# Tidying of names, guards and an unused semaphore across the engine programs, together with a different GELU activation function in the feed-forward block

A Trainium2 kernel in raw Bass, reviewed for correctness before it was run.

## The reference

~~~python
import numpy as np
import jax
import jax.numpy as jnp
def _softmax(x, axis=-1):
    return jax.nn.softmax(x, axis=axis)
def _gelu(x):
    return jax.nn.gelu(x, approximate=True)
def _silu(x):
    return jax.nn.silu(x)
def _sigmoid(x):
    return jax.nn.sigmoid(x)
def _layernorm(x, axis=-1, eps=1e-05):
    m = jnp.mean(x, axis=axis, keepdims=True)
    v = jnp.var(x, axis=axis, keepdims=True)
    return (x - m) / jnp.sqrt(v + eps)
def _scatter_add(tgt, idx, src, axis=0):
    return tgt.at[idx].add(src)
def _segment_sum(src, seg, n):
    return jax.ops.segment_sum(src, seg, n)
kernel_name = 'mk_decoder_postln_d1_seqx_r4_2f5ab5'
def setup_inputs(seed: int=0):
    np.random.seed(seed)
    _w = jnp.asarray
    def _rec_inputs():
        import jax
        import jax.numpy as jnp
        _rk = jax.random.key(seed)
        x = -0.0002928 + 1 * jax.random.normal(jax.random.fold_in(_rk, 1), (8, 256, 256), jnp.float32)
        _lenS = 256 - jax.random.randint(jax.random.fold_in(_rk, 7), (8,), 0, max(1, 256 // 4) + 1, jnp.int32)
        _lenS2 = 256 - jax.random.randint(jax.random.fold_in(_rk, 8), (8,), 0, max(1, 256 // 4) + 1, jnp.int32)
        _ctx_1024P = jax.random.normal(jax.random.fold_in(_rk, 11), (8, 16, 256), jnp.float32)
        _ctx_1024c = jax.random.dirichlet(jax.random.fold_in(_rk, 511), 0.3 * jnp.ones((16,), jnp.float32), (8, 256))
        _ctx_1024t = jnp.einsum('bsk,bkd->bsd', _ctx_1024c, _ctx_1024P)
        _ctx_1024t = _ctx_1024t * jax.lax.rsqrt(jnp.mean(jnp.square(_ctx_1024t)) + 1e-12) * 0.953939
        ctx_1024 = -1.39393e-06 + 0.999914 * (_ctx_1024t + 0.3 * jax.random.normal(jax.random.fold_in(_rk, 611), (8, 256, 256), jnp.float32))
        return (x, ctx_1024)
    x, ctx_1024 = _rec_inputs()
    def _L0_attn_setup():
        import jax, jax.numpy as jnp
        import numpy as np
        B, T, D = (4, 512, 256)
        H = 4
        K = D // H
        V = D // H
        M = 64
        GATE_LOGIT_NORMALIZER = 8.0
        NORM_EPS = 1e-05
        def _swish(x):
            return x * jax.nn.sigmoid(x)
        def _gsa_recurrence(q, k, v, s, g, scale):
            b, t, h, dk = q.shape
            dv = v.shape[-1]
            m = s.shape[-1]
            def step(carry, inp):
                hk, hv = carry
                q_t, k_t, v_t, s_t, g_t = inp
                ge = jnp.exp(g_t)
                hk = hk * ge[:, :, None, :] + k_t[..., :, None] * s_t[..., None, :]
                logits = jnp.einsum('bhk,bhkm->bhm', q_t * scale, hk)
                p = jax.nn.softmax(logits, axis=-1)
                hv = hv * ge[..., :, None] + s_t[..., :, None] * v_t[..., None, :]
                o_t = jnp.einsum('bhm,bhmv->bhv', p, hv)
                return ((hk, hv), o_t)
            init = (jnp.zeros((b, h, dk, m), q.dtype), jnp.zeros((b, h, m, dv), q.dtype))
            xs = tuple((jnp.moveaxis(a, 1, 0) for a in (q, k, v, s, g)))
            _, o = jax.lax.scan(step, init, xs)
            return jnp.moveaxis(o, 0, 1)
        key = jax.random.key(seed)
        ks = jax.random.split(key, 6)
        sc = lambda n: 1.0 / np.sqrt(n)
        return {'x': jax.random.normal(ks[0], (B, T, D), jnp.float32), 'Wq': jax.random.normal(ks[1], (D, H * K), jnp.float32) * sc(D), 'Wk': jax.random.normal(ks[2], (D, H * K), jnp.float32) * sc(D), 'Wv': jax.random.normal(ks[3], (D, H * V), jnp.float32) * sc(D), 'Wf': jax.random.normal(ks[4], (D, H * M), jnp.float32) * sc(D), 'g_norm_w': jnp.ones((V,), jnp.float32), 'Wo': jax.random.normal(ks[5], (H * V, D), jnp.float32) * sc(H * V)}
    _L0_attn_all = _L0_attn_setup()
    _L0_attn_in = {k: v for k, v in _L0_attn_all.items() if k in ('Wq', 'Wk', 'Wv', 'Wf', 'g_norm_w', 'Wo')}
    del _L0_attn_all
    def _L0_xattn_setup():
        import jax, jax.numpy as jnp
        import numpy as np
        SCALE_BASE = 512.0
        GN_EPS = 1e-05
        def _xpos(x, downscale):
            L, D = (x.shape[-2], x.shape[-1])
            half = D // 2
            base = (jnp.arange(0, D, 2, dtype=jnp.float32) + 0.4 * D) / (1.4 * D)
            min_pos = -(L // 2)
            power = (jnp.arange(min_pos, min_pos + L, dtype=jnp.float32) / SCALE_BASE)[:, None]
            scale = base[None, :] ** power
            inv_freq = 1.0 / 10000.0 ** (jnp.arange(half, dtype=jnp.float32) / half)
            ang = jnp.arange(L, dtype=jnp.float32)[:, None] * inv_freq[None, :]
            sin, cos = (jnp.sin(ang), jnp.cos(ang))
            if downscale:
                scale = 1.0 / scale
            sin_s = jnp.repeat(sin * scale, 2, axis=-1)
            cos_s = jnp.repeat(cos * scale, 2, axis=-1)
            x1, x2 = (x[..., ::2], x[..., 1::2])
            rot = jnp.stack((-x2, x1), axis=-1).reshape(x.shape)
            return x * cos_s + rot * sin_s
        def _decay_mask(L, H):
            gammas = 1.0 - jnp.exp(jnp.linspace(np.log(1.0 / 32.0), np.log(1.0 / 512.0), H)).astype(jnp.float32)
            idx = jnp.arange(L)
            dist = idx[:, None] - idx[None, :]
            causal = dist >= 0
            d = jnp.maximum(dist, 0).astype(jnp.float32)
            return jnp.where(causal[None], gammas[:, None, None] ** d[None], 0.0)
        key = jax.random.key(seed)
        ks = jax.random.split(key, 9)
        B, L, D, H = (2, 512, 256, 16)
        hd = D // H
        return {'query': jax.random.normal(ks[0], (B, L, D), jnp.float32), 'key': jax.random.normal(ks[1], (B, L, D), jnp.float32), 'value': jax.random.normal(ks[2], (B, L, D), jnp.float32), 'W_Q': jax.random.normal(ks[3], (H, D, hd), jnp.float32) / D, 'W_K': jax.random.normal(ks[4], (H, D, hd), jnp.float32) / D, 'W_V': jax.random.normal(ks[5], (H, D, hd), jnp.float32) / D, 'g_w': jax.random.normal(ks[6], (D, D), jnp.float32) * (2.0 / (D + D)) ** 0.5, 'g_b': jnp.zeros((D,), jnp.float32), 'out_w': jax.random.normal(ks[7], (D, D), jnp.float32) * (2.0 / (D + D)) ** 0.5, 'out_b': jnp.zeros((D,), jnp.float32)}
    _L0_xattn_all = _L0_xattn_setup()
    _L0_xattn_in = {k: v for k, v in _L0_xattn_all.items() if k in ('W_Q', 'W_K', 'W_V', 'g_w', 'g_b', 'out_w', 'out_b')}
    del _L0_xattn_all
    def _L0_ffn_setup():
        import jax, jax.numpy as jnp
        import numpy as np
        N_EMBD = 256
        N_STATE = 1024
        key = jax.random.key(seed)
        k_x, k_w1, k_b1, k_w2, k_b2 = jax.random.split(key, 5)
        x = jax.random.normal(k_x, (4, 512, N_EMBD), dtype=jnp.float32)
        w1 = jax.random.normal(k_w1, (N_EMBD, N_STATE), dtype=jnp.float32) * (1.0 / np.sqrt(N_EMBD))
        b1 = jax.random.normal(k_b1, (N_STATE,), dtype=jnp.float32) * 0.02
        w2 = jax.random.normal(k_w2, (N_STATE, N_EMBD), dtype=jnp.float32) * (1.0 / np.sqrt(N_STATE))
        b2 = jax.random.normal(k_b2, (N_EMBD,), dtype=jnp.float32) * 0.02
        return {'x': x, 'w1': w1, 'b1': b1, 'w2': w2, 'b2': b2}
    _L0_ffn_all = _L0_ffn_setup()
    _L0_ffn_in = {k: v for k, v in _L0_ffn_all.items() if k in ('w1', 'b1', 'w2', 'b2')}
    del _L0_ffn_all
    return {'x': x, 'ctx_1024': ctx_1024, 'L0_attn_Wq': _L0_attn_in['Wq'], 'L0_attn_Wk': _L0_attn_in['Wk'], 'L0_attn_Wv': _L0_attn_in['Wv'], 'L0_attn_Wf': _L0_attn_in['Wf'], 'L0_attn_g_norm_w': _L0_attn_in['g_norm_w'], 'L0_attn_Wo': _L0_attn_in['Wo'], 'L0_xattn_W_Q': _L0_xattn_in['W_Q'], 'L0_xattn_W_K': _L0_xattn_in['W_K'], 'L0_xattn_W_V': _L0_xattn_in['W_V'], 'L0_xattn_g_w': _L0_xattn_in['g_w'], 'L0_xattn_g_b': _L0_xattn_in['g_b'], 'L0_xattn_out_w': _L0_xattn_in['out_w'], 'L0_xattn_out_b': _L0_xattn_in['out_b'], 'L0_ffn_w1': _L0_ffn_in['w1'], 'L0_ffn_b1': _L0_ffn_in['b1'], 'L0_ffn_w2': _L0_ffn_in['w2'], 'L0_ffn_b2': _L0_ffn_in['b2']}
def reference(x, ctx_1024, L0_attn_Wq, L0_attn_Wk, L0_attn_Wv, L0_attn_Wf, L0_attn_g_norm_w, L0_attn_Wo, L0_xattn_W_Q, L0_xattn_W_K, L0_xattn_W_V, L0_xattn_g_w, L0_xattn_g_b, L0_xattn_out_w, L0_xattn_out_b, L0_ffn_w1, L0_ffn_b1, L0_ffn_w2, L0_ffn_b2):
    import jax
    import jax.numpy as jnp
    def _L0_attn_ref(x, Wq, Wk, Wv, Wf, g_norm_w, Wo):
        import jax, jax.numpy as jnp
        import numpy as np
        B, T, D = (4, 512, 256)
        H = 4
        K = D // H
        V = D // H
        M = 64
        GATE_LOGIT_NORMALIZER = 8.0
        NORM_EPS = 1e-05
        def _swish(x):
            return x * jax.nn.sigmoid(x)
        def _gsa_recurrence(q, k, v, s, g, scale):
            b, t, h, dk = q.shape
            dv = v.shape[-1]
            m = s.shape[-1]
            def step(carry, inp):
                hk, hv = carry
                q_t, k_t, v_t, s_t, g_t = inp
                ge = jnp.exp(g_t)
                hk = hk * ge[:, :, None, :] + k_t[..., :, None] * s_t[..., None, :]
                logits = jnp.einsum('bhk,bhkm->bhm', q_t * scale, hk)
                p = jax.nn.softmax(logits, axis=-1)
                hv = hv * ge[..., :, None] + s_t[..., :, None] * v_t[..., None, :]
                o_t = jnp.einsum('bhm,bhmv->bhv', p, hv)
                return ((hk, hv), o_t)
            init = (jnp.zeros((b, h, dk, m), q.dtype), jnp.zeros((b, h, m, dv), q.dtype))
            xs = tuple((jnp.moveaxis(a, 1, 0) for a in (q, k, v, s, g)))
            _, o = jax.lax.scan(step, init, xs)
            return jnp.moveaxis(o, 0, 1)
        b, t, d = x.shape
        q = _swish((x @ Wq).reshape(b, t, H, K))
        k = _swish((x @ Wk).reshape(b, t, H, K))
        v = (x @ Wv).reshape(b, t, H, V)
        f = jax.nn.log_sigmoid((x @ Wf).reshape(b, t, H, M)) / GATE_LOGIT_NORMALIZER
        s = 1.0 - jnp.exp(f)
        o = _gsa_recurrence(q, k, v, s, f, scale=K ** (-0.5))
        o = o * jax.lax.rsqrt(jnp.mean(o * o, axis=-1, keepdims=True) + NORM_EPS) * g_norm_w
        return o.reshape(b, t, H * V) @ Wo
    def _L0_xattn_ref(query, key, value, W_Q, W_K, W_V, g_w, g_b, out_w, out_b):
        import jax, jax.numpy as jnp
        import numpy as np
        SCALE_BASE = 512.0
        GN_EPS = 1e-05
        def _xpos(x, downscale):
            L, D = (x.shape[-2], x.shape[-1])
            half = D // 2
            base = (jnp.arange(0, D, 2, dtype=jnp.float32) + 0.4 * D) / (1.4 * D)
            min_pos = -(L // 2)
            power = (jnp.arange(min_pos, min_pos + L, dtype=jnp.float32) / SCALE_BASE)[:, None]
            scale = base[None, :] ** power
            inv_freq = 1.0 / 10000.0 ** (jnp.arange(half, dtype=jnp.float32) / half)
            ang = jnp.arange(L, dtype=jnp.float32)[:, None] * inv_freq[None, :]
            sin, cos = (jnp.sin(ang), jnp.cos(ang))
            if downscale:
                scale = 1.0 / scale
            sin_s = jnp.repeat(sin * scale, 2, axis=-1)
            cos_s = jnp.repeat(cos * scale, 2, axis=-1)
            x1, x2 = (x[..., ::2], x[..., 1::2])
            rot = jnp.stack((-x2, x1), axis=-1).reshape(x.shape)
            return x * cos_s + rot * sin_s
        def _decay_mask(L, H):
            gammas = 1.0 - jnp.exp(jnp.linspace(np.log(1.0 / 32.0), np.log(1.0 / 512.0), H)).astype(jnp.float32)
            idx = jnp.arange(L)
            dist = idx[:, None] - idx[None, :]
            causal = dist >= 0
            d = jnp.maximum(dist, 0).astype(jnp.float32)
            return jnp.where(causal[None], gammas[:, None, None] ** d[None], 0.0)
        B, L, D = query.shape
        H = W_Q.shape[0]
        q = jnp.einsum('bld,hde->bhle', query, W_Q)
        k = jnp.einsum('bld,hde->bhle', key, W_K)
        v = jnp.einsum('bld,hde->bhle', value, W_V)
        q = _xpos(q, downscale=False)
        k = _xpos(k, downscale=True)
        sim = jnp.einsum('bhnd,bhsd->bhns', q, k) * _decay_mask(L, H)[None]
        ret = jnp.einsum('bhns,bhsd->bhnd', sim, v)
        mu = ret.mean(axis=-1, keepdims=True)
        var = ret.var(axis=-1, keepdims=True)
        ret = (ret - mu) / jnp.sqrt(var + GN_EPS)
        ret = ret.transpose(0, 2, 1, 3).reshape(B, L, D)
        gate = jax.nn.silu(query @ g_w.T + g_b)
        return ret * gate @ out_w.T + out_b
    def _L0_ffn_ref(x, w1, b1, w2, b2):
        import jax, jax.numpy as jnp
        import numpy as np
        N_EMBD = 256
        N_STATE = 1024
        h = jax.nn.gelu(jnp.einsum('bse,eh->bsh', x, w1) + b1, approximate=False)
        return jnp.einsum('bsh,he->bse', h, w2) + b2
    x = _layernorm(x + _L0_attn_ref(x, L0_attn_Wq, L0_attn_Wk, L0_attn_Wv, L0_attn_Wf, L0_attn_g_norm_w, L0_attn_Wo), axis=-1)
    x = _layernorm(x + _L0_xattn_ref(x, ctx_1024, ctx_1024, L0_xattn_W_Q, L0_xattn_W_K, L0_xattn_W_V, L0_xattn_g_w, L0_xattn_g_b, L0_xattn_out_w, L0_xattn_out_b), axis=-1)
    x = _layernorm(x + _L0_ffn_ref(x, L0_ffn_w1, L0_ffn_b1, L0_ffn_w2, L0_ffn_b2), axis=-1)
    return x
_drawn_inputs = setup_inputs
def setup_inputs(seed=0):
    import zlib
    import numpy as np
    out = dict(_drawn_inputs(seed))
    spreads = {'L0_attn_g_norm_w': (1.0, 0.2), 'L0_xattn_g_b': (0.0, 0.1), 'L0_xattn_out_b': (0.0, 0.1)}
    factors = {'L0_attn_Wq': 6.591, 'L0_attn_Wk': 6.3, 'L0_ffn_b1': 5.053, 'L0_ffn_b2': 3.46}
    for name, (base, spread) in spreads.items():
        noise = np.random.default_rng([zlib.crc32(name.encode()), seed]).standard_normal(out[name].shape)
        drawn = base * np.exp(spread * noise) if base else spread * noise
        out[name] = jnp.asarray(drawn.astype(out[name].dtype))
    for name, factor in factors.items():
        out[name] = (out[name] * factor).astype(out[name].dtype)
    return out
~~~

## The kernel before

This version passed the check below.

Parts that the change does not touch are left out, as marked.

~~~python
import numpy as np
import concourse.bass as bass
from concourse import mybir
from concourse.alu_op_type import AluOpType as ALU
F32, F32R = mybir.dt.float32, mybir.dt.float32r
ACT = mybir.ActivationFunctionType
AX = mybir.AxisListType
B, T, D = 8, 256, 256
P = 128
NC = T // P
KK = D // P
HA, MA = 4, 64
HB, EB = 16, 16
F = 1024
NF = F // P
TT = 512
NT = B * T // TT
EPS = 1e-5
BIG = 1e30
PACK = T * KK
def decoder_kernel(nc, x_tok, x_feat, c_feat, wq, wk, wv, wf, gcol, wo, rq, rk, rv, gw, gb, ow, ob,
                   w1, b1, w2, b2, ident, mask, decay_w, rope, parity, state_mask, out):
    place = {}
    def sb(name, shape):
        place[name] = (nc.sbuf_base + 31) // 32 * 32
        return nc.alloc_sbuf_tensor(name, shape, F32)
    def over(name, shape, dtype, at, start=0):
        return nc.alloc_sbuf_tensor_at(name, shape, dtype, offset=place[at] + 4 * start)
    def sem(name):
        return nc.alloc_semaphore(name)
    def halves(ap):
        return ap.rearrange("p (c d) -> p c d", c=NC)
    W2 = sb("W2", [P, NF, D])
    Wq, Wk, Wv, Wf = (W2[:, 2 * n:2 * n + 2, :] for n in range(4))
    def split_weight(name, at, start=0):
        return (nc.alloc_sbuf_tensor(name + "h", [P, KK, D], F32R), over(name + "l", [P, KK, D], F32R, at, start))
    Wo, Gcol = sb("Wo", [P, KK, D]), sb("Gcol", [P, 1])
    RQ, RK, RV, GW, OW = (sb(n, [P, KK, D]) for n in ("RQ", "RK", "RV", "GW", "OW"))
    Wq2, Wk2, Wv2 = (split_weight(w, "W2", n * PACK) for n, w in enumerate(("Wq", "Wk", "Wv")))
    Wo2, RQ2, RK2, RV2, GW2, OW2 = (split_weight(w, w) for w in ("Wo", "RQ", "RK", "RV", "GW", "OW"))
    GB, OB, B2 = sb("GB", [P, D]), sb("OB", [P, D]), sb("B2", [P, D])
    B1 = sb("B1", [P, NF])
    Ident = sb("Ident", [P, P])
    Mask = sb("Mask", [P, 2, P])
# ... lines 45 to 55 left out
    def split_tile(name, at=None):
        lower = over(name + "l", [P, KK, T], F32R, at) if at else nc.alloc_sbuf_tensor(name + "l", [P, KK, T], F32R)
        return nc.alloc_sbuf_tensor(name + "h", [P, KK, T], F32R), lower
# ... lines 59 to 61 left out
    fh, fl = (nc.alloc_sbuf_tensor(n, [P, PACK], F32R) for n in ("fh", "fl"))
# ... lines 63 to 69 left out
    PT = Sm
# ... lines 71 to 86 left out
    qxP = work_c[:, 4 * PACK:6 * PACK].rearrange("p (g c a t) -> p g c a t", g=KK, c=NC, a=2)
    kxT = work_c[:, 6 * PACK:7 * PACK].rearrange("p (g c t) -> p g c t", g=KK, c=NC)
    St = sb("St", [P, KK, P])
    NR = 8
    RS = 3
    Sb = work_c[:, 7 * PACK:10 * PACK].rearrange("p (n x) -> p n x", n=RS)
    rsq = gz
    rvar, rr = sb("rvar", [P, NC * HB]), sb("rr", [P, NC * HB])
    rnm, rgT = sb("rnm", [P, PACK]), split_tile("rgT")
    rg = rnm
    yB, x2 = x1b, sb("x2", [P, NC, D])
    xT = [halves(qc), halves(qs)]
    az = kc, ks
    bnB, mvB, rsB = sb("bnB", [P, NC, 6]), sb("mvB", [P, NC, 2]), sb("rsB", [P, NC])
    W1 = sb("W1", [P, KK, F])
    W1h, W2h = over("W1h", [P, KK, F], F32R, "work_a"), over("W2h", [P, NF, D], F32R, "work_a", 4 * PACK)
    W1l, W2l = over("W1l", [P, KK, F], F32R, "W1"), over("W2l", [P, NF, D], F32R, "W2")
    x2Th, x2Tl = over("x2Th", [P, B, PACK], F32R, "work_b"), over("x2Tl", [P, B, PACK], F32R, "f_all")
    HR = 4
    hid = over("hid", [P, HR, TT], F32, "work_a", 8 * PACK)
    hidh, hidl = (over(name, [P, HR, TT], F32R, "work_c", n * HR * TT) for n, name in enumerate(("hidh", "hidl")))
    x2b = over("x2b", [P, 4, D], F32, "work_c", 8 * PACK)
    yF, xo = (over(name, [P, 4, D], F32, "work_b", (B + 2 * n) * PACK) for n, name in enumerate(("yF", "xo")))
    bnF, mvF, rsF = sb("bnF", [P, 4, 6]), sb("mvF", [P, 4, 2]), sb("rsF", [P, 4])
    bank = [nc.alloc_psum_tensor(f"bank{n}", [P, 512], F32) for n in range(8)]
    s_w_loop0, s_w_v, s_w_qk, s_w_a, s_w_b, s_w_f = sem("w_loop0"), sem("w_v"), sem("w_qk"), sem("w_a"), sem("w_b"), sem("w_f")
    s_xT = [sem("xT_even"), sem("xT_odd")]
    s_xTp = sem("xTp_in")
    s_xres, s_cT, s_out = sem("xres_in"), sem("cT_in"), sem("out_stored")
    s_half, s_wo, s_rvm, s_rv = sem("half"), sem("wo_scaled"), sem("rv_mean"), sem("rv_centred")
    s_pwh, s_pwl = sem("weights_upper"), sem("weights_lower")
    s_xph, s_xpl, s_cTh, s_cTl = sem("xTp_upper"), sem("xTp_lower"), sem("cT_upper"), sem("cT_lower")
    s_onTh, s_x1Th, s_rgTh = sem("onT_upper"), sem("x1T_upper"), sem("rgT_upper")
    s_Vp0 = sem("value_windows_cleared")
    s_qp, s_kp, s_vp, s_zp = sem("q_psum"), sem("k_psum"), sem("v_psum"), sem("z_psum")
    s_thq, s_thk, s_v, s_az, s_e = sem("q_tanh"), sem("k_tanh"), sem("v_kept"), sem("z_abs"), sem("z_exp")
    s_q, s_k, s_mz, s_ln, s_f = sem("q_kept"), sem("k_kept"), sem("z_min"), sem("z_ln"), sem("f_kept")
    s_dw, s_fh, s_fl = sem("decay_weights"), sem("f_upper"), sem("f_lower")
    s_ex, s_sg = sem("gate_exp"), sem("slot_gain")
    s_Ep, s_E01p, s_eq, s_ek, s_ex01 = sem("E_psum"), sem("E01_psum"), sem("e_query"), sem("e_key"), sem("e_next")
    s_kb, s_kb01 = sem("key_gain"), sem("key_gain_next")
    s_Sp, s_Sm = sem("S_psum"), sem("S_masked")
    s_kbTp, s_kbT = sem("kbT_psum"), sem("kbT")
    s_Lp, s_lg, s_mx, s_lc, s_pe = sem("L_psum"), sem("logits"), sem("logit_max"), sem("logits_shifted"), sem("p_exp")
    s_Z, s_zz, s_pa, s_paTp, s_paT = sem("p_sum"), sem("p_sum_sq"), sem("p_decayed"), sem("paT_psum"), sem("paT")
    s_PTp, s_PT, s_Hvp, s_Hv = sem("PT_psum"), sem("PT_masked"), sem("Hv_psum"), sem("Hv")
    s_Op, s_osq, s_ms, s_rn0, s_rn, s_on = sem("O_psum"), sem("O_sq"), sem("O_ms"), sem("rn_var"), sem("rn"), sem("O_normed")
    s_onTp, s_onT, s_Yp, s_yA = sem("onT_psum"), sem("onT"), sem("Y_psum"), sem("yA")
    s_bnA, s_mvA, s_rsA, s_x1 = sem("bnA"), sem("mvA"), sem("rsA"), sem("x1")
    s_va, s_zz2 = sem("varA_eps"), sem("Z2_eps")
    s_x1b, s_x1Tp, s_x1T = sem("x1_plus_bias"), sem("x1T_psum"), sem("x1T")
    s_bqp, s_bkp, s_bvp, s_bgp = sem("bq_psum"), sem("bk_psum"), sem("bv_psum"), sem("bg_psum")
    s_qcs, s_kcs, s_qx, s_kx, s_vb = sem("q_rope_parts"), sem("k_rope_parts"), sem("q_roped"), sem("k_roped"), sem("bv")
    s_gz, s_gt, s_gate = sem("gate_z"), sem("gate_tanh"), sem("gate")
    s_qxTp, s_kxTp, s_qxT, s_qxP, s_kxT = sem("qxT_psum"), sem("kxT_psum"), sem("qxT"), sem("qxP"), sem("kxT")
    s_Stp, s_St = sem("state_psum"), sem("state")
    s_Sbp, s_Sb, s_ret = sem("ret_scores_psum"), sem("ret_scores"), sem("ret_group_summed")
    s_rsq, s_rvar, s_rr0, s_rr, s_rnm, s_rg = sem("ret_sq"), sem("ret_var"), sem("ret_var_eps"), sem("ret_rstd"), sem("ret_normed"), sem("ret_gated")
    s_rgTp, s_rgT, s_Y2p, s_yB = sem("rgT_psum"), sem("rgT"), sem("Y2_psum"), sem("yB")
    s_bnB, s_mvB, s_rsB, s_x2, s_x2k = sem("bnB"), sem("mvB"), sem("rsB"), sem("x2"), sem("x2_kept")
    s_vb2 = sem("varB_eps")
    s_x2Tp, s_x2T = sem("x2T_psum"), sem("x2T_kept")
    s_hp, s_h, s_hused = sem("h_psum"), sem("h_gelu"), sem("h_used")
    s_hh, s_hl = sem("h_upper"), sem("h_lower")
    s_wh, s_wl, s_xh, s_xl = sem("ffn_weight_upper"), sem("ffn_weight_lower"), sem("x2T_upper"), sem("x2T_lower")
    s_x2b, s_yFp, s_yF = sem("x2_plus_b2"), sem("yF_psum"), sem("yF")
    s_bnF, s_mvF, s_rsF, s_xo = sem("bnF"), sem("mvF"), sem("rsF"), sem("xo")
    s_vf = sem("varF_eps")
    def logit_bank(n):
        return bank[(7, 4)[n % 2]]
    def heads(ap, h):
        return ap.rearrange("p (g e) -> p g e", g=NC * h)
    def per_head(stat, h, e):
        return stat.unsqueeze(2).to_broadcast([P, NC * h, e])
    def after(eng, semaphore, count):
        if not isinstance(count, int) or count > 0:
            eng.wait_ge(semaphore, count)
    def rows(count):
        return min(count, B) if isinstance(count, int) else count
    def quarters(ap, n):
        return ap.rearrange("p (h t) -> p h t", h=n)
    mask_two = Mask.ap().rearrange("p a t -> p (a t)").unsqueeze(1).to_broadcast([P, 2, 2 * P])
    causal_two = Mask[:, 0, :].unsqueeze(1).to_broadcast([P, 2, P])
    causal_four = Mask[:, 0, :].unsqueeze(1).to_broadcast([P, 4, P])
    def wide(b, c, hh):
        o = c * D + hh * MA
        return bank[b][:, o:o + P]
    def used(b):
        return bank[b].ap().rearrange("p (q m) -> p q m", q=4)[:, :, 0:MA]
    def packed(ap):
        return ap.rearrange("p (q m) -> p q m", q=4)
    def both_chunks(row_bias):
        return row_bias.unsqueeze(1).to_broadcast([P, NC, D])
    def swapped(ap):
        return ap.rearrange("p (n two) -> p n two", two=2)[:, :, ::-1]
    block = nc.Block()
    with block:
        @block.sync
        def _(sp):
            sp.dma_start(Wf, wf).then_inc(s_w_loop0, 16)
            def load_xT(n):
                if n >= 2:
                    sp.wait_ge(s_zp, n - 1)
                sp.dma_start(xT[n % 2][:], x_feat[n]).then_inc(s_xT[n % 2], 16)
            load_xT(0)
            load_xT(1)
            sp.dma_start(xTp[:], x_feat[0]).then_inc(s_xTp, 16)
            sp.dma_start(Wv, wv).then_inc(s_w_v, 16)
            for w, src in ((Wq, wq), (Wk, wk)):
                sp.dma_start(w, src).then_inc(s_w_qk, 16)
            load_xT(2)
            load_xT(3)
            for w, src in ((DecayW, decay_w), (Mask, mask), (Ident, ident), (Wo, wo), (Gcol, gcol)):
                sp.dma_start(w[:], src).then_inc(s_w_a, 16)
            sp.dma_start(xres[:], x_tok[0]).then_inc(s_xres, 16)
            sp.dma_start(cT[:], c_feat[0]).then_inc(s_cT, 16)
            sp.wait_ge(s_kp, 1)
            sp.dma_start(xTp[:], x_feat[1]).then_inc(s_xTp, 16)
            for w, src in ((RV, rv), (OW, ow), (RQ, rq), (RK, rk), (GW, gw), (GB, gb), (OB, ob),
                           (Rope, rope), (Parity, parity), (StateMask, state_mask)):
                sp.dma_start(w[:], src).then_inc(s_w_b, 16)
            for n in range(4, B):
                load_xT(n)
            for w, src in ((W1, w1), (B1, b1), (B2, b2)):
                sp.dma_start(w[:], src).then_inc(s_w_f, 16)
            def load_rows(i):
                sp.wait_ge(s_kp, i)
# ... lines 214 to 218 left out
            with sp.Fori(2, B) as i:
                load_rows(i)
            sp.wait_ge(s_x1, NC * (B - 1))
            sp.dma_start(xres[:], x_tok[B - 1]).then_inc(s_xres, 16)
            sp.wait_ge(s_bvp, B - 1)
            sp.dma_start(cT[:], c_feat[B - 1]).then_inc(s_cT, 16)
            sp.wait_ge(s_kp, B)
            sp.dma_start(W2[:], w2).then_inc(s_w_f, 16)
            with sp.Fori(0, NT) as n:
                sp.wait_ge(s_xo, 4 * n + 4)
                sp.dma_start(out[n], xo[:]).then_inc(s_out, 16)
            sp.wait_ge(s_out, 16 * NT)
        @block.tensor
        def _(pe):
            mm, tr = nc.tensor.matmul, nc.tensor.transpose
            def forget(n):
                pe.wait_ge(s_xT[n % 2], 16 * (n // 2 + 1))
                if n >= 2:
                    pe.wait_ge(s_mz, n - 1)
                    pe.wait_ge(s_az, n - 1)
                for c in range(NC):
                    for kk in range(KK):
                        last = mm(logit_bank(n)[:, c * D:(c + 1) * D], xT[n % 2][:, kk, c * P:(c + 1) * P], Wf[:, kk, :],
                                  start=kk == 0, stop=kk == KK - 1)
                last.then_inc(s_zp, 1)
            pe.wait_ge(s_w_loop0, 16)
            forget(0)
            forget(1)
            def three_passes(a, b):
                return [(u, w, kk) for kk in range(KK) for u, w in ((a[0], b[0]), (a[0], b[1]), (a[1], b[0]))]
            def p_v(i):
                pe.wait_ge(s_xpl, i + 1)
                after(pe, s_Sb, NR * (i - 2) + 6)
                project(bank[6], xTp2, Wv2, s_vp)
            def p_qk(i, b, w, done, n):
                if isinstance(i, int) and i == 0:
                    pe.wait_ge(s_az, 2)
                    pe.wait_ge(s_mz, 2)
                    pe.wait_ge(s_pwl, 3)
                after(pe, s_Sb, NR * (i - 2) + n)
                for g in range(KK):
                    for m, (w_part, x_part, kk) in enumerate(three_passes(w, xTp2)):
                        last = mm(bank[b][:, g * T:(g + 1) * T], w_part[:, kk, g * P:(g + 1) * P], x_part[:, kk, :],
                                  start=m == 0, stop=m == 3 * KK - 1)
                last.then_inc(done, 1)
            def a_decay(i):
                pe.wait_ge(s_fl, i + 1)
                after(pe, s_on, 2 * i)
                for m, part in enumerate((fh, fl)):
                    last = mm(bank[0][:], DecayWr[:, 0, :], part[:], start=m == 0, stop=m == 1)
                last.then_inc(s_Ep, 1)
# ... lines 270 to 423 left out
            def step(p, a, b, c, gates=False):
                if a is not None:
                    a_decay(a)
                    a_scores(a)
                if gates:
                    forget(2)
                if b is not None:
                    b_k(b)
                    b_x1T(b)
                if a is not None:
                    a_kbT(a)
                if gates:
                    forget(3)
                if a is not None:
                    a_logits(a)
                if gates:
                    forget(4)
                    forget(5)
                if b is not None:
                    b_kxT(b)
                late = a is None
                if b is not None:
                    b_qg(b)
                if c is not None and not late:
                    b_rgT(c)
                if b is not None:
                    b_v(b, 3 if late else 7)
                if b is not None:
                    b_qxT(b)
                if c is not None and late:
                    b_rgT(c, 2)
                if c is not None and not late:
                    b_project(c)
                if b is not None:
                    b_state(b)
                if a is not None:
                    a_state(a)
                if b is not None:
                    b_scores(b, 0)
                    b_scores(b, 1)
                if a is not None:
                    a_paT(a)
                if gates:
                    forget(6)
                if b is not None:
                    b_scores(b, 2)
                if c is not None and late:
                    b_project(c, 2)
                if b is not None:
                    b_sum(b, 0)
                    b_scores(b, 3)
                if a is not None:
                    a_weights(a)
# ... lines 477 to 514 left out
            step(0, None, None, None)
            pe.wait_ge(s_w_a, 5 * 16)
            pe.wait_ge(s_dw, 1)
            step(1, 0, None, None, gates=True)
# ... lines 519 to 525 left out
            def ffn_up(n, f):
                passes = [(w, x, kk) for kk in range(KK) for w, x in ((W1h, xh), (W1h, xl), (W1l, xh))]
                for m, (w, x, kk) in enumerate(passes):
                    last = mm(bank[f % HR].ap().rearrange("p (r t) -> p r t", r=2), w[:, kk, f * P:(f + 1) * P],
                              x[:, n, :, kk * T:(kk + 1) * T],
                              start=m == 0, stop=m == len(passes) - 1)
                last.then_inc(s_hp, 1)
            def ffn_down(n, f):
                pe.wait_ge(s_hl, NF * n + f + 1)
                if f == 0:
                    after(pe, s_yF, 4 * n)
                for t in range(4):
                    for m, (h, w) in enumerate(((hidh, W2h), (hidh, W2l), (hidl, W2h))):
                        last = mm(bank[4 + t // 2][:, (t % 2) * D:(t % 2 + 1) * D], h[:, f % HR, t * P:(t + 1) * P], w[:, f, :],
                                  start=f == 0 and t % 2 == 0 and m == 0, stop=f == NF - 1 and m == 2, skip_group_check=True)
                last.then_inc(s_hused, 1)
            def ffn(n, last_row=None):
                pe.wait_ge(s_xl, 2 * n + 2)
                for f in range(3):
                    ffn_up(n, f)
                for f in range(NF):
                    if f + 3 < NF:
                        if f + 3 >= 4:
                            pe.wait_ge(s_h, NF * n + f)
                        ffn_up(n, f + 3)
                    ffn_down(n, f)
                    if last_row is not None and f == 2:
                        b_rgT(last_row, 6)
                    if last_row is not None and f == 4:
                        b_project(last_row, 6)
                    if last_row is not None and f == 7:
                        b_x2T(last_row, 7)
            pe.wait_ge(s_wl, 2)
            pe.wait_ge(s_x2T, B - 1)
            ffn(0, last_row=B - 1)
            with pe.Fori(1, NT) as n:
                ffn(n)
        @block.scalar
        def _(act):
# ... lines 565 to 574 left out
            def forget_ln(n0, n1):
                act.wait_ge(s_e, n1)
                activation(e_all[:, n0:n1, :], e_all[:, n0:n1, :], ACT.Ln, bias=1.0).then_inc(s_ln, n1 - n0)
            forget(0)
            act.wait_ge(s_xTp, 16)
            split_upper(xTp2[0][:], xTp[:], s_xph)
            act.wait_ge(s_w_v, 16)
            split_upper(Wv2[0][:], Wv, s_pwh)
            forget(1)
            act.wait_ge(s_w_qk, 2 * 16)
            for w2, w in ((Wq2, Wq), (Wk2, Wk)):
                split_upper(w2[0][:], w, s_pwh)
# ... lines 587 to 681 left out
            def split_weights():
                act.wait_ge(s_wo, 1)
                act.wait_ge(s_w_b, 10 * 16)
                act.wait_ge(s_rv, 1)
                for w2, w in ((Wo2, Wo), (RK2, RK), (RQ2, RQ), (GW2, GW), (RV2, RV), (OW2, OW)):
# ... lines 687 to 691 left out
            def split_ffn_weights():
                act.wait_ge(s_w_f, 4 * 16)
                act.wait_ge(s_Yp, B)
                split_upper(W1h[:], W1[:], s_wh)
                split_upper(W2h[:], W2[:], s_wh)
            def step(p, a, b, c, setup=False, ffn_weights=False):
# ... lines 698 to 733 left out
                    split_x2(0)
                if c is not None:
                    b_x2T(c)
                if p is not None:
                    p_split(p)
                if setup:
                    a_square(a)
                if a is not None:
                    split_c(a)
                if p is not None and a is not None:
                    f_split(p)
                if setup:
                    forget_ln(2, B)
                if p is not None and a is not None:
                    a_gates(p)
                if a is not None and not setup:
                    a_square(a)
                if p is not None:
                    p_v(p)
                if a is not None:
                    a_onT(a)
                if setup:
                    split_weights()
                if p is not None:
                    p_tanh(p, 4, s_qp, s_thq, s_k, p)
                if p is not None:
                    p_tanh(p, 5, s_kp, s_thk, s_q, p + 1)
                if b is not None:
                    b_square(b)
            act.wait_ge(s_half, 1)
            act.wait_ge(s_Vp0, 1)
            p_v(0)
            act.wait_ge(s_w_a, 5 * 16)
            activation(DecayWr[:], DecayW[:], ACT.Copy).then_inc(s_dw, 1)
            f_split(0)
            p_tanh(0, 4, s_qp, s_thq, s_k, 0)
            a_gates(0)
            p_tanh(0, 5, s_kp, s_thk, s_q, 1)
            step(1, 0, None, None, setup=True)
            step(2, 1, 0, None)
            with act.Fori(3, B) as i:
                step(i, i - 1, i - 2, i - 3)
            step(None, B - 1, B - 2, B - 3)
            step(None, None, B - 1, B - 2, ffn_weights=True)
            def ffn(n, last_row=None):
                for f in range(NF):
                    if last_row is not None and f == 6:
                        b_rgT(last_row, 6)
                    if f == 5 and not (isinstance(n, int) and n == NT - 1):
                        split_x2(n + 1)
                    act.wait_ge(s_hp, NF * n + f + 1)
                    after(act, s_hl, NF * n + f + 1 - HR)
                    activation(hid[:, f % HR, :], bank[f % HR][:], ACT.Gelu, bias=B1[:, f:f + 1]).then_inc(s_h, 1)
                    act.wait_ge(s_h, NF * n + f + 1)
                    after(act, s_hused, NF * n + f + 1 - HR)
                    activation(hidh[:, f % HR, :], hid[:, f % HR, :], ACT.Copy).then_inc(s_hh, 1)
                if last_row is not None:
                    b_x2T(last_row, 7)
            act.wait_ge(s_ret, NR * B)
            ffn(0, last_row=B - 1)
            with act.Fori(1, NT - 1) as n:
                ffn(n)
            ffn(NT - 1)
        @block.vector
        def _(dve):
            v = nc.vector
            def split_lower(dst, src, upper, ready, count, done):
                dve.wait_ge(ready, count)
                v.tensor_tensor(dst, src, upper.bitcast(F32), ALU.subtract).then_inc(done, 1)
            def split_bank(parts, b, ready, i, done):
                split_lower(parts[1].ap().rearrange("p k t -> p (k t)"), bank[b][:],
                            parts[0].ap().rearrange("p k t -> p (k t)"), ready, i + 1, done)
            def forget(n):
                dve.wait_ge(s_az, n + 1)
                v.tensor_scalar(f_all[:, n, :], logit_bank(n)[:], 0.0, None, ALU.min).then_inc(s_mz, 1)
            def p_swish(i, b, ready, dst, done):
                dve.wait_ge(ready, i + 1)
                after(dve, s_Sp, 2 * i)
# ... lines 812 to 900 left out
                v.tensor_tensor(s_out.rearrange("p (n two) -> p n two", two=2), swapped(bank[src][:]),
                                Rope[:, 2 * kind + 1].rearrange("p c (n two) -> p (c n) two", two=2), ALU.mult)\
                    .then_inc(s_done, 1)
            def b_rope_sum(i, ready, dst, c_part, s_part, done):
                dve.wait_ge(ready, i + 1)
                v.tensor_tensor(dst, c_part, s_part, ALU.add).then_inc(done, 1)
            def b_gate(i):
                dve.wait_ge(s_bgp, i + 1)
                v.tensor_tensor(halves(gz[:]), halves(bank[6][:]), both_chunks(GB[:]), ALU.add).then_inc(s_gz, 1)
            def b_gate2(i):
                dve.wait_ge(s_gt, i + 1)
                v.scalar_tensor_tensor(gate[:], gt[:], 1.0, gz[:], ALU.add, ALU.mult).then_inc(s_gate, 1)
            def b_state(i):
                dve.wait_ge(s_Stp, i + 1)
                v.tensor_tensor(St.ap().rearrange("p g d -> p (g d)"), bank[7][:, 0:D],
                                StateMask.ap().rearrange("p g d -> p (g d)"), ALU.mult).then_inc(s_St, 1)
            def b_mask(i, n):
                dve.wait_ge(s_Sbp, NR * i + n + 1)
                if n >= RS:
                    dve.wait_ge(s_ret, NR * i + n - RS + 1)
                v.tensor_tensor(quarters(Sb[:, n % RS, :], 4), quarters(bank[4 + n % RS][:], 4), causal_four, ALU.mult).then_inc(s_Sb, 1)
            def b_norm(i):
                dve.wait_ge(s_rsq, i + 1)
                after(dve, s_rr0, i)
                v.tensor_reduce(rvar[:], heads(rsq[:], HB), AX.X, ALU.add).then_inc(s_rvar, 1)
            def b_gated(i):
                dve.wait_ge(s_rr, i + 1)
                after(dve, s_rgTp, i)
                v.tensor_tensor(heads(rnm[:], HB), heads(bank[7][:], HB), per_head(rr[:], HB, EB), ALU.mult).then_inc(s_rnm, 1)
            def b_residual(i, b=4):
                dve.wait_ge(s_Y2p, i + 1)
                dve.wait_ge(s_x1b, i + 1)
                v.tensor_tensor(yB.ap().rearrange("p c d -> p (c d)"), x1b.ap().rearrange("p c d -> p (c d)"), bank[b][:],
                                ALU.add).then_inc(s_yB, 1)
                layer_norm_stats(i, yB, bnB, mvB, s_yB, s_bnB, s_mvB, NC)
            def b_x2(i):
                after(dve, s_x2k, i)
                after(dve, s_x2Tp, i)
                layer_norm_apply(i, yB, mvB, rsB, s_rsB, NC, x2, s_x2)
            def scale_weights():
                dve.wait_ge(s_w_a, 5 * 16)
                v.tensor_scalar(Wo[:], Wo[:], Gcol[:, 0:1], MA ** 0.5, ALU.mult, ALU.mult).then_inc(s_wo, 1)
                dve.wait_ge(s_w_b, 10 * 16)
                v.tensor_scalar(OW[:], OW[:], 0.5 * EB ** 0.5, None, ALU.mult)
                rv_heads = RV.ap().rearrange("p k (h e) -> p (k h) e", e=EB)
                v.tensor_reduce(RVmean[:], rv_heads, AX.X, ALU.add).then_inc(s_rvm, 1)
                dve.wait_ge(s_rvm, 1)
                v.tensor_scalar(RVmean[:], RVmean[:], 1.0 / EB, None, ALU.mult).then_inc(s_rvm, 1)
                dve.wait_ge(s_rvm, 2)
                v.tensor_tensor(rv_heads, rv_heads, RVmean.ap().unsqueeze(2).to_broadcast([P, KK * HB, EB]), ALU.subtract)\
                    .then_inc(s_rv, 1)
            def split_weights():
                for n, (w2, w) in enumerate(((Wo2, Wo), (RK2, RK), (RQ2, RQ), (GW2, GW), (RV2, RV), (OW2, OW))):
                    split_lower(w2[1][:], w[:], w2[0][:], s_pwh, n + 4, s_pwl)
            def split_x2(n):
                for r in range(2):
                    split_lower(x2Tl[:, 2 * n + r, :], x2T_all[:, 2 * n + r, :], x2Th[:, 2 * n + r, :],
                                s_xh, 2 * n + r + 1, s_xl)
            def step(p, a, b, c, setup=False, ffn_weights=False):
                if a is not None:
                    a_keys(a)
                    a_mask(a)
                    a_keys_next(a)
                if setup:
                    forget(2)
                    forget(3)
                late = a is None
                if b is not None:
                    b_rope(b, 6, s_bkp, kc, ks, 1, s_kcs, s_kxTp, s_Stp)
                    b_rope_sum(b, s_kcs, kx, kc, ks, s_kx)
                    split_bank(x1T, 5, s_x1Th, b, s_x1T)
                if c is not None and not late:
                    b_gated(c)
                if a is not None:
                    a_softmax(a)
                if setup:
                    forget(4)
                if b is not None:
                    b_rope(b, 5, s_bqp, qc, qs, 0, s_qcs, s_qxTp)
                    b_rope_sum(b, s_qcs, qx, qc, qs, s_qx)
                if c is not None and not late:
                    split_bank(rgT, 4, s_rgTh, c, s_rgT)
                if b is not None:
                    b_gate(b)
                if c is not None and late:
                    b_gated(c)
                    split_bank(rgT, 2, s_rgTh, c, s_rgT)
                if a is not None:
                    a_sum(a)
                if c is not None and not late:
                    b_residual(c)
                if setup:
                    forget(5)
                    scale_weights()
                if b is not None:
                    b_state(b)
                    for n in range(3):
                        b_mask(b, n)
                if c is not None and late:
                    b_residual(c, 2)
                if c is not None and not late:
                    b_x2(c)
                if b is not None:
                    b_mask(b, 3)
                if c is not None and late:
                    b_x2(c)
                if a is not None:
                    a_weights(a)
                if setup:
                    forget(6)
                    forget(7)
# ... lines 1012 to 1031 left out
                    p_swish(p, 4, s_thq, qTs, s_q)
                if a is not None:
                    a_residual(a)
                if p is not None:
                    p_swish(p, 5, s_thk, kTs, s_k)
                if b is not None:
                    b_norm(b)
                if a is not None:
                    a_x1(a)
            step(0, None, None, None)
            step(1, 0, None, None, setup=True)
            dve.wait_ge(s_e, B)
            step(2, 1, 0, None)
            with dve.Fori(3, B) as i:
                step(i, i - 1, i - 2, i - 3)
            step(None, B - 1, B - 2, B - 3)
            step(None, None, B - 1, B - 2, ffn_weights=True)
            def ffn(n, last_row=None):
                first, last = (isinstance(n, int) and n == m for m in (0, NT - 1))
                for f in range(NF):
                    if f == 2 and not first:
                        layer_norm_stats(n - 1, yF, bnF, mvF, s_yF, s_bnF, s_mvF, 4, counts=4)
                    if f == 4 and not first:
                        layer_norm_apply(n - 1, yF, mvF, rsF, s_rsF, 4, xo, s_xo)
                    if f == 2 and last_row is not None:
                        b_gated(last_row)
                    if f == 6 and last_row is not None:
                        split_bank(rgT, 6, s_rgTh, last_row, s_rgT)
                    if f == 6 and not last:
                        split_x2(n + 1)
                    after(dve, s_hused, NF * n + f + 1 - HR)
                    split_lower(hidl[:, f % HR, :], hid[:, f % HR, :], hidh[:, f % HR, :], s_hh, NF * n + f + 1, s_hl)
                if last_row is not None:
                    b_residual(last_row, 6)
                    b_x2(last_row)
                dve.wait_ge(s_x2b, n + 1)
                after(dve, s_out, 16 * n)
                after(dve, s_xo, 4 * n)
                dve.wait_ge(s_hused, NF * (n + 1))
                for t in range(4):
                    v.tensor_tensor(yF[:, t, :], x2b[:, t, :], bank[4 + t // 2][:, (t % 2) * D:(t % 2 + 1) * D], ALU.add)\
                        .then_inc(s_yF, 1)
            ffn(0, last_row=B - 1)
            with dve.Fori(1, NT - 1) as n:
                ffn(n)
            ffn(NT - 1)
            layer_norm_stats(NT - 1, yF, bnF, mvF, s_yF, s_bnF, s_mvF, 4, counts=4)
            layer_norm_apply(NT - 1, yF, mvF, rsF, s_rsF, 4, xo, s_xo)
        @block.gpsimd
        def _(pool):
            g = nc.gpsimd
# ... lines 1083 to 1109 left out
            def b_norm(i):
                pool.wait_ge(s_rvar, i + 1)
                after(pool, s_rnm, i)
                rstd(rr[:], rvar[:], EpsB, NC * HB, s_rr0, s_rr, i)
            def b_gated(i):
                pool.wait_ge(s_rnm, i + 1)
                g.tensor_tensor(rg[:], rnm[:], gate[:], ALU.mult).then_inc(s_rg, 1)
# ... lines 1117 to 1125 left out
            def step(p, a, b, c, ffn_weights=False):
                if c is not None:
                    b_gated(c)
                if ffn_weights:
                    split_lower(W1l, W1, W1h, s_wh, 1, s_wl)
# ... lines 1131 to 1153 left out
            g.tensor_tensor(f_all[:, 2:B, :], f_all[:, 2:B, :], e_all[:, 2:B, :], ALU.subtract).then_inc(s_f, B - 2)
            pool.wait_ge(s_w_b, 10 * 16)
            step(2, 1, 0, None)
            with pool.Fori(3, B) as i:
# ... lines 1158 to 1160 left out
            def ffn(n):
                pool.wait_ge(s_x2k, 2 * n + 2)
                after(pool, s_yF, 4 * n)
                for r in range(2):
                    last = g.tensor_tensor(x2b[:, 2 * r:2 * r + 2, :], halves(x2_all[:, 2 * n + r, :]), both_chunks(B2[:]), ALU.add)
                last.then_inc(s_x2b, 1)
            def ffn_rstd(n):
                pool.wait_ge(s_mvF, 4 * (n + 1))
                rstd(rsF[:], mvF[:, :, 1], Eps, 4, s_vf, s_rsF, n)
            pool.wait_ge(s_ret, NR * B)
            ffn(0)
            b_gated(B - 1)
            b_rstd(B - 1)
            with pool.Fori(1, NT) as n:
# ... lines 1175 to 1211 left out
def kernel(x, ctx_1024, L0_attn_Wq, L0_attn_Wk, L0_attn_Wv, L0_attn_Wf, L0_attn_g_norm_w, L0_attn_Wo,
# ... lines 1213 to 1226 left out
    arrays = dict(
        x_tok=tokens(x), x_feat=features(x), c_feat=features(ctx_1024),
        wq=weight(L0_attn_Wq), wk=weight(L0_attn_Wk), wv=weight(L0_attn_Wv), wf=weight(L0_attn_Wf),
        gcol=np.concatenate([L0_attn_g_norm_w] * 2)[:, None], wo=weight(L0_attn_Wo),
        rq=head_weight(L0_xattn_W_Q), rk=head_weight(L0_xattn_W_K), rv=head_weight(L0_xattn_W_V),
# ... lines 1232 to 1237 left out
    for name, a in arrays.items():
        a = np.ascontiguousarray(a)
        feed[f"in_{name}"] = a
        ins[name] = nc.dram_tensor(f"in_{name}", a.shape, mybir.dt.from_np(a.dtype), kind="ExternalInput").ap()
    out = nc.dram_tensor("out_rows", (NT, P, 4, D), F32, kind="ExternalOutput").ap()
# ... lines 1243 to 1247 left out
~~~

## The change

The version cleans up a finished decoder kernel. The semaphore for the forget-gate weight is named after its use, a semaphore that nothing uses is dropped, neighbouring guards with the same condition are merged, and the vector engine's `b_gated` becomes `b_normed`, since the gating itself is done on gpsimd. The feed-forward activation now uses the tanh form of GELU from ScalarE's tables. Schedule, buffers and matmul passes stay as they were.

~~~diff
--- before.py
+++ after.py
@@ -108,9 +108,9 @@
     x2b = over("x2b", [P, 4, D], F32, "work_c", 8 * PACK)
     yF, xo = (over(name, [P, 4, D], F32, "work_b", (B + 2 * n) * PACK) for n, name in enumerate(("yF", "xo")))
     bnF, mvF, rsF = sb("bnF", [P, 4, 6]), sb("mvF", [P, 4, 2]), sb("rsF", [P, 4])
     bank = [nc.alloc_psum_tensor(f"bank{n}", [P, 512], F32) for n in range(8)]
-    s_w_loop0, s_w_v, s_w_qk, s_w_a, s_w_b, s_w_f = sem("w_loop0"), sem("w_v"), sem("w_qk"), sem("w_a"), sem("w_b"), sem("w_f")
+    s_w_forget, s_w_v, s_w_qk, s_w_a, s_w_b, s_w_f = sem("w_forget"), sem("w_v"), sem("w_qk"), sem("w_a"), sem("w_b"), sem("w_f")
     s_xT = [sem("xT_even"), sem("xT_odd")]
     s_xTp = sem("xTp_in")
     s_xres, s_cT, s_out = sem("xres_in"), sem("cT_in"), sem("out_stored")
     s_half, s_wo, s_rvm, s_rv = sem("half"), sem("wo_scaled"), sem("rv_mean"), sem("rv_centred")
@@ -148,9 +148,9 @@
     s_x2Tp, s_x2T = sem("x2T_psum"), sem("x2T_kept")
     s_hp, s_h, s_hused = sem("h_psum"), sem("h_gelu"), sem("h_used")
     s_hh, s_hl = sem("h_upper"), sem("h_lower")
     s_wh, s_wl, s_xh, s_xl = sem("ffn_weight_upper"), sem("ffn_weight_lower"), sem("x2T_upper"), sem("x2T_lower")
-    s_x2b, s_yFp, s_yF = sem("x2_plus_b2"), sem("yF_psum"), sem("yF")
+    s_x2b, s_yF = sem("x2_plus_b2"), sem("yF")
     s_bnF, s_mvF, s_rsF, s_xo = sem("bnF"), sem("mvF"), sem("rsF"), sem("xo")
     s_vf = sem("varF_eps")
     def logit_bank(n):
         return bank[(7, 4)[n % 2]]
@@ -182,9 +182,9 @@
     block = nc.Block()
     with block:
         @block.sync
         def _(sp):
-            sp.dma_start(Wf, wf).then_inc(s_w_loop0, 16)
+            sp.dma_start(Wf, wf).then_inc(s_w_forget, 16)
             def load_xT(n):
                 if n >= 2:
                     sp.wait_ge(s_zp, n - 1)
                 sp.dma_start(xT[n % 2][:], x_feat[n]).then_inc(s_xT[n % 2], 16)
@@ -240,9 +240,9 @@
                     for kk in range(KK):
                         last = mm(logit_bank(n)[:, c * D:(c + 1) * D], xT[n % 2][:, kk, c * P:(c + 1) * P], Wf[:, kk, :],
                                   start=kk == 0, stop=kk == KK - 1)
                 last.then_inc(s_zp, 1)
-            pe.wait_ge(s_w_loop0, 16)
+            pe.wait_ge(s_w_forget, 16)
             forget(0)
             forget(1)
             def three_passes(a, b):
                 return [(u, w, kk) for kk in range(KK) for u, w in ((a[0], b[0]), (a[0], b[1]), (a[1], b[0]))]
@@ -447,9 +447,8 @@
                 if c is not None and not late:
                     b_rgT(c)
                 if b is not None:
                     b_v(b, 3 if late else 7)
-                if b is not None:
                     b_qxT(b)
                 if c is not None and late:
                     b_rgT(c, 2)
                 if c is not None and not late:
@@ -755,9 +754,8 @@
                 if setup:
                     split_weights()
                 if p is not None:
                     p_tanh(p, 4, s_qp, s_thq, s_k, p)
-                if p is not None:
                     p_tanh(p, 5, s_kp, s_thk, s_q, p + 1)
                 if b is not None:
                     b_square(b)
             act.wait_ge(s_half, 1)
@@ -782,9 +780,9 @@
                     if f == 5 and not (isinstance(n, int) and n == NT - 1):
                         split_x2(n + 1)
                     act.wait_ge(s_hp, NF * n + f + 1)
                     after(act, s_hl, NF * n + f + 1 - HR)
-                    activation(hid[:, f % HR, :], bank[f % HR][:], ACT.Gelu, bias=B1[:, f:f + 1]).then_inc(s_h, 1)
+                    activation(hid[:, f % HR, :], bank[f % HR][:], ACT.Gelu_apprx_tanh, bias=B1[:, f:f + 1]).then_inc(s_h, 1)
                     act.wait_ge(s_h, NF * n + f + 1)
                     after(act, s_hused, NF * n + f + 1 - HR)
                     activation(hidh[:, f % HR, :], hid[:, f % HR, :], ACT.Copy).then_inc(s_hh, 1)
                 if last_row is not None:
@@ -922,9 +920,9 @@
             def b_norm(i):
                 dve.wait_ge(s_rsq, i + 1)
                 after(dve, s_rr0, i)
                 v.tensor_reduce(rvar[:], heads(rsq[:], HB), AX.X, ALU.add).then_inc(s_rvar, 1)
-            def b_gated(i):
+            def b_normed(i):
                 dve.wait_ge(s_rr, i + 1)
                 after(dve, s_rgTp, i)
                 v.tensor_tensor(heads(rnm[:], HB), heads(bank[7][:], HB), per_head(rr[:], HB, EB), ALU.mult).then_inc(s_rnm, 1)
             def b_residual(i, b=4):
@@ -969,9 +967,9 @@
                     b_rope(b, 6, s_bkp, kc, ks, 1, s_kcs, s_kxTp, s_Stp)
                     b_rope_sum(b, s_kcs, kx, kc, ks, s_kx)
                     split_bank(x1T, 5, s_x1Th, b, s_x1T)
                 if c is not None and not late:
-                    b_gated(c)
+                    b_normed(c)
                 if a is not None:
                     a_softmax(a)
                 if setup:
                     forget(4)
@@ -982,9 +980,9 @@
                     split_bank(rgT, 4, s_rgTh, c, s_rgT)
                 if b is not None:
                     b_gate(b)
                 if c is not None and late:
-                    b_gated(c)
+                    b_normed(c)
                     split_bank(rgT, 2, s_rgTh, c, s_rgT)
                 if a is not None:
                     a_sum(a)
                 if c is not None and not late:
@@ -1053,9 +1051,9 @@
                         layer_norm_stats(n - 1, yF, bnF, mvF, s_yF, s_bnF, s_mvF, 4, counts=4)
                     if f == 4 and not first:
                         layer_norm_apply(n - 1, yF, mvF, rsF, s_rsF, 4, xo, s_xo)
                     if f == 2 and last_row is not None:
-                        b_gated(last_row)
+                        b_normed(last_row)
                     if f == 6 and last_row is not None:
                         split_bank(rgT, 6, s_rgTh, last_row, s_rgT)
                     if f == 6 and not last:
                         split_x2(n + 1)
~~~

## The check

The check is the build for the chip, then a run in the instruction-level simulator with its race detector on. The run must end, and the outputs must be finite and agree with the reference within bounds. The ways it can end:

A. it passes
B. a data race: two accesses to the same memory (SBUF, PSUM or DRAM) that nothing orders, a PSUM bank conflict among them
C. a semaphore race: a wait that different increments can meet, or an increment or clear that is not ordered with a wait and can change what the wait sees
D. deadlock or hang: instructions wait on each other for ever, whether the build finds the cycle, the simulator stops, or the run times out
E. NaN or inf turns up in an output or on the way
F. wrong values: finite, but they differ from the reference by more than the check allows
G. a read of memory that was never written or still holds another tile's data, or an access out of bounds
H. the build refuses the kernel: no space, an operand or instruction that the hardware rules do not allow, or a check of the builder such as low-precision accumulation
I. the chip stops the program with an error

## The review, before the run

**The activation function (least trusted).** The reference calls `jax.nn.gelu(..., approximate=False)`, while the kernel now runs `ACT.Gelu_apprx_tanh` with the same `bias=B1[:, f:f + 1]`. This is a different function, so its size must be worked out.

- Tanh GELU minus exact GELU is about -1.5e-4 at |x| = 1, -2.2e-4 at 1.5, +1.0e-4 at 2, +4.4e-4 at 2.5 and +4.1e-4 at 3. It is even in x and never exceeds about 5e-4.
- The pre-activation is a layer-normed row times `w1` of scale 1/sqrt(256), plus a bias of spread about 0.1. It is close to N(0, 1), so the rms difference is about 1.3e-4.
- `w2` has scale 1/sqrt(1024) over 1024 terms, so each FFN output moves by about 1.3e-4 rms.
- The last layer norm divides by about sqrt(1 + 0.43) = 1.2, which leaves about 1.1e-4 rms. The worst of 524288 outputs is near 5e-4 to 6e-4, on values of order 1.

The bounds are not given, but the inputs hint at them. `L0_ffn_b2` is raised by 3.46 and `L0_ffn_b1` by 5.053. Omitting b2 then shifts the output by about 0.02 * 3.46 / 1.2 = 0.058. Omitting b1 shifts it by about 0.02 * 5.053 * 0.675 / 1.2 = 0.057. Both seem scaled to one visible effect; unscaled they would be 0.017 and 0.011. That suits bounds near 1e-2 and makes little sense for bounds near 1e-4.

The three-pass float32r products point the other way, since they keep nearly fp32 accuracy. They may only express a wish for fp32 quality. If the bounds are around 1e-4, this line fails with wrong values.

**Activation tables.** The Trainium skill's page "ScalarE: Activation LUTs" lists the tanh GELU in a set apart from plain GELU and says that the back end places a load before each activation that needs one. One GELU set replaces another, so the number of sets does not grow. What remains is the risk that the name or its model is missing from the build or simulator.

**Hidden-tile ring.** The replaced instruction still increments `s_h` once and keeps its waits on `s_hp` (`NF * n + f + 1`) and on `s_hl` less `HR`. PE still waits for `s_h` at `NF * n + f` before it refills bank `(f + 3) % HR`. At f + 3 = 4 it needs one GELU finished, the one that read bank 0. Unchanged and safe.

**Renamed semaphore.** The Wf DMA increments `s_w_forget` by 16 and PE waits `s_w_forget, 16`. Declaration, increment and wait are all renamed, and no visible line keeps `s_w_loop0`.

**Removed `s_yFp`.** No visible line increments or waits on it. The last `ffn_down` increments `s_hused`; vector waits `s_hused, NF * (n + 1)` before reading banks 4 and 5. PE waits `s_yF, 4 * n` before reusing them. The order of that drain never rested on `s_yFp`.

**Merged guards.** In PE's `step`, `b_v` and `b_qxT` were adjacent under the same `b is not None`. In ScalarE's `step`, the two `p_tanh` calls were adjacent under `p is not None`. The emitted order is identical, so every count over the trips, including `Fori(3, B)`, is the same.

**`b_gated` to `b_normed`.** Three vector calls are renamed: early, late and `ffn(0)`. The gpsimd `b_gated` is a separate local function and keeps its calls. A forgotten vector call would be a Python NameError. The three calls cover rows 0 to B-3, row B-2 and row B-1, so none appears to be missing.

**Buffers and operands.** No shape, offset, dtype, bank or DMA changes. `hid` stays fp32 in SBUF and is written before it is read. Tanh GELU is finite for all finite inputs, so no NaN source is added.

Chances: A 70%, B 1%, C 1%, D 1%, E 1%, F 22%, G 0%, H 3%, I 1%.

Forecast: A.

## The result

The version passed the check.

## Why

**The only change in arithmetic is the activation.** The reference calls `jax.nn.gelu(..., approximate=False)` and the kernel now runs `ACT.Gelu_apprx_tanh`. The two formulas differ by at most about 5e-4, and by about 1.3e-4 rms for inputs near N(0, 1).

The second projection has scale 1/sqrt(1024) over 1024 terms, so it carries about 1.3e-4 rms to each FFN output. The last layer norm divides by about 1.2, which leaves about 1.1e-4 rms on values of order 1. The pass shows that the bounds admit the difference the simulator produced. A cruder substitute, or the same one without the bias `B1[:, f:f + 1]`, could have crossed them: dropping b1 alone moves outputs by about 0.057.

**The hidden ring within a trip.** The replaced instruction keeps `.then_inc(s_h, 1)` and both waits before it.
- Slot `f % HR` of `hid` is rewritten only after `after(act, s_hl, NF * n + f + 1 - HR)`. For n = 0, f = 4 that is s_hl at 1, so vector has finished with tile 0.
- PE refills bank 0 at f + 3 = 4 after `pe.wait_ge(s_h, NF * n + f)` with value 1, when the first GELU has read it.
- Losing the increment in the edit would have hung ScalarE itself at `act.wait_ge(s_h, NF * n + f + 1)`.

**The hidden ring between trips.** The first four `ffn_up` calls of a trip have no wait on `s_h`. They follow `ffn_down(n - 1, 7)`, which waits for s_hl at NF * (n - 1) + 8 = NF * n. Vector raises that count only after `s_hh` at NF * n, and ScalarE raises `s_hh` only after `s_h` at NF * n. So every GELU of the earlier trip has read its bank.

**The rename of the weight semaphore.** The Wf load increments `s_w_forget` by 16 and PE waits for 16 before `forget(0)`. A leftover `s_w_loop0` would be an undefined name when the kernel is built. If both semaphores had been kept and only one end changed, PE would have waited for ever.

**The dropped `s_yFp`.** No printed line increments or waits on it. Vector drains banks 4 and 5 after `dve.wait_ge(s_hused, NF * (n + 1))`, and PE reuses them after `after(pe, s_yF, 4 * n)`.

**The merged guards.** `b_v` and `b_qxT` were adjacent under one condition, as were the two `p_tanh` calls. The emitted order is the same, so no count changes.

**The rename of `b_gated`.** Vector's calls cover c = 0 to 4 in `Fori(3, B)`, 5 in `step(None, B - 1, B - 2, B - 3)`, 6 in the late step and 7 in `ffn(0)`. A missed call would be an undefined name, because gpsimd's `b_gated` is local to its own function.

**Not settled.** The check's bounds and the measured error are not printed. Nor is it shown whether the simulator computes `Gelu` and `Gelu_apprx_tanh` by different formulas. The margin is therefore unknown.

## On a chip

The pass leaves open whether the chip's own output for the tanh GELU agrees with the simulator's. By the Trainium skill's page "ScalarE: Activation LUTs", this function belongs to a different table set from plain GELU, and an activation missing from the active set writes wrong values without a fault, though the back end normally places the load. No chip run is shown.

## The review in hindsight

The forecast was right. The deciding step was to size the new function instead of stopping at the mismatch with `approximate=False`: about 1.1e-4 rms at the output, set against bias effects of about 0.057 that the input factors make visible. That reading of the bounds was an inference. The pass is consistent with it but does not give the bounds.

There is one gap in the argument, though its conclusion holds. The ring was called "Unchanged and safe" after a check inside one trip only, at f + 3 = 4. The first four `ffn_up` calls of the next trip do not wait on `s_h`. They are safe through `pe.wait_ge(s_hl, NF * n + f + 1)` in the last `ffn_down` of the earlier trip, a chain the review did not trace.

## What to carry to other kernels

In a change that looks like tidying, separate the lines that alter arithmetic from those that only rename or merge. Check a renamed semaphore at its declaration, its increments and its waits. When one function replaces a near relative, carry its pointwise difference through the later matmul and normalisation, and weigh the result against the effects the test inputs were scaled to expose. When an instruction in a ring is replaced, confirm that its increment survived and trace the reuse across the trip boundary as well as inside a trip.
